# Matrix product with an embedding table, divided by positive row sums

A Trainium2 kernel in raw Bass, and a series of changes to it. Each change is traced through the code, then its result is given.

The 12500 buckets are cut into four quarters of 3125, one per group of 32 partitions, and walked in six looped steps of 448 columns and a last step of 437 that is taken in three column parts for each half of the batch. The SP and Pool queues load x into four tiles; VectorE transposes them in 32×32 blocks into `tt`, while ScalarE adds up the rows through `accum_out` into slots of `partial`, and VectorE adds some columns of the last step. TensorE accumulates the products with the embedding rows in two PSUM banks, one per half. At the end VectorE adds the slots, TensorE folds the quarters and transposes the accumulators back, and VectorE multiplies by the reciprocal and copies where the sum is positive. Semaphores order the engines and the loads: `tile_transposed` and `tile_summed` free an x tile, `half_multiplied` frees `tt` and `et`, and `part_landed` marks the last step's loads of x.

## The reference

~~~python
import numpy as np
import jax
import jax.numpy as jnp
def _softmax(x, axis=-1):
    return jax.nn.softmax(x, axis=axis)
def _gelu(x):
    return jax.nn.gelu(x, approximate=True)
def _silu(x):
    return jax.nn.silu(x)
def _sigmoid(x):
    return jax.nn.sigmoid(x)
def _layernorm(x, axis=-1, eps=1e-05):
    m = jnp.mean(x, axis=axis, keepdims=True)
    v = jnp.var(x, axis=axis, keepdims=True)
    return (x - m) / jnp.sqrt(v + eps)
def _scatter_add(tgt, idx, src, axis=0):
    return tgt.at[idx].add(src)
def _segment_sum(src, seg, n):
    return jax.ops.segment_sum(src, seg, n)
kernel_name = 'mk_rec_standalone_d1_rec_r8_07ea0b'
def setup_inputs(seed: int=0):
    np.random.seed(seed)
    _w = jnp.asarray
    def _rec_inputs():
        import jax
        import jax.numpy as jnp
        _rk = jax.random.key(seed)
        r_inputs = jax.random.uniform(jax.random.fold_in(_rk, 1), (1024, 12500), jnp.float32, 0.0, 1)
        return r_inputs
    r_inputs = _rec_inputs()
    def _L0_rec_setup():
        import jax, jax.numpy as jnp
        import numpy as np
        BATCH = 256
        BUCKETS = 12500
        DIM = 64
        key = jax.random.key(seed)
        k1, k2 = jax.random.split(key)
        inputs = jax.random.uniform(k1, (BATCH, BUCKETS), dtype=jnp.float32)
        embeddings = jax.random.normal(k2, (BUCKETS, DIM), dtype=jnp.float32)
        return {'inputs': inputs, 'embeddings': embeddings}
    _L0_rec_all = _L0_rec_setup()
    _L0_rec_in = {k: v for k, v in _L0_rec_all.items() if k in ('embeddings',)}
    del _L0_rec_all
    return {'r_inputs': r_inputs, 'L0_rec_embeddings': _L0_rec_in['embeddings']}
def reference(r_inputs, L0_rec_embeddings):
    import jax
    import jax.numpy as jnp
    def _L0_rec_ref(inputs, embeddings):
        import jax, jax.numpy as jnp
        import numpy as np
        BATCH = 256
        BUCKETS = 12500
        DIM = 64
        out = jnp.matmul(inputs, embeddings)
        s = jnp.sum(inputs, axis=-1, keepdims=True)
        out = jnp.where(s > 0, out / s, jnp.zeros_like(out))
        return out
    y = _L0_rec_ref(r_inputs, L0_rec_embeddings)
    return y
_drawn_inputs = setup_inputs
def setup_inputs(seed=0):
    import zlib
    import numpy as np
    out = dict(_drawn_inputs(seed))
    spreads = {}
    factors = {}
    for name, (base, spread) in spreads.items():
        noise = np.random.default_rng([zlib.crc32(name.encode()), seed]).standard_normal(out[name].shape)
        drawn = base * np.exp(spread * noise) if base else spread * noise
        out[name] = jnp.asarray(drawn.astype(out[name].dtype))
    for name, factor in factors.items():
        out[name] = (out[name] * factor).astype(out[name].dtype)
    return out
~~~

## The kernel

This version passes the check below.

~~~python
import concourse.bass as bass
from concourse import mybir
from contextlib import ExitStack
def rec_kernel(nc: bass.Bass, x: bass.AP, emb: bass.AP, out: bass.AP):
    fp32 = mybir.dt.float32
    bf16 = mybir.dt.bfloat16
    u32 = mybir.dt.uint32
    ALU = mybir.AluOpType
    ACT = mybir.ActivationFunctionType
    AX = mybir.AxisListType
    BATCH, BUCKETS = x.shape
    DIM = emb.shape[1]
    P = 128
    ROWS = 32
    QUARTERS = P // ROWS
    QCOLS = BUCKETS // QUARTERS
    PAIR = 2 * ROWS
    PAIRS = 7
    CHUNKS = 2 * PAIRS
    COLS = PAIRS * PAIR
    STEPS = -(-QCOLS // COLS)
    LAST = STEPS - 1
    LAST_COLS = QCOLS - LAST * COLS
    LAST_FULL = LAST_COLS // PAIR
    LAST_REST = LAST_COLS % PAIR
    TILES = 4
    GROUPS = BATCH // ROWS // TILES
    TROWS = GROUPS * ROWS
    LOOPED = 6
    PARTS = [(0, 3), (3, 5), (5, 7)]
    SLOTS = STEPS + 2
    assert LOOPED == LAST and LOOPED % 2 == 0 and QCOLS * QUARTERS == BUCKETS
    x_view = x.rearrange("(g r) (i k) -> i r g k", r=ROWS, i=QUARTERS)
    def emb_rows(i, start, pairs):
        a = i * QCOLS + start
        return emb[bass.ds(a, pairs * PAIR), :].rearrange("(q r t) d -> r q (t d)", r=ROWS, t=2)
    ctx = ExitStack()
    with ctx:
        def sb(name, shape, dt=fp32):
            return ctx.enter_context(nc.sbuf_tensor(name, shape, dt))
        def ps(name):
            return ctx.enter_context(nc.psum_tensor(name, [P, 512], fp32))
        def sem(name):
            return ctx.enter_context(nc.semaphore(name))
        x_all = sb("x_all", [P, TILES * GROUPS, COLS])
        xt = [x_all[:, GROUPS * k:GROUPS * (k + 1), :] for k in range(TILES)]
        tt = [sb(f"transposed{k}", [P, CHUNKS, TROWS]) for k in range(TILES)]
        et = [sb(f"emb{n}", [P, PAIRS, 2 * DIM]) for n in range(2)]
        e_last = sb("emb_last", [P, PAIRS, 2 * DIM])
        dump = sb("dump", [P, GROUPS, COLS], bf16)
        table_dump = sb("table_dump", [P, 1])
        partial = sb("partial_sums", [P, SLOTS, TILES * GROUPS])
        quarter_sums = sb("quarter_sums", [P, TILES * GROUPS])
        ident = sb("ident", [P, P])
        fold = sb("fold", [P, ROWS])
        zeros = sb("zeros", [P, TROWS], bf16)
        acc_sb = [sb(f"acc_sb{h}", [P, TROWS]) for h in range(2)]
        rowsum = sb("rowsum", [P, TILES * 2])
        inverse = sb("inverse", [P, TILES * 2])
        positive = sb("positive", [P, TILES * 2], u32)
        scaled = sb("scaled", [P, 4, 2, DIM])
        result = sb("result", [P, 4, 2, DIM])
        acc = [ps(f"acc{h}") for h in range(2)]
        sum_ps = [ps(f"sum_ps{h}") for h in range(2)]
        flip = [ps(f"flip{h}") for h in range(2)]
        x_landed = [[sem(f"x_landed{q}_{k}") for k in range(TILES)] for q in range(2)]
        part_landed = [[sem(f"part_landed{h}_{m}") for m in range(len(PARTS))] for h in range(2)]
        e_landed = [sem(f"e_landed{n}") for n in range(2)]
        e_last_landed = sem("e_last_landed")
        tile_transposed = sem("tile_transposed")
        tile_summed = sem("tile_summed")
        half_multiplied = [sem(f"half_multiplied{h}") for h in range(2)]
        zeros_ready = sem("zeros_ready")
        pads_ready = sem("pads_ready")
        pad_cleared = sem("pad_cleared")
        ident_zeroed = sem("ident_zeroed")
        ident_ready = sem("ident_ready")
        fold_ready = sem("fold_ready")
        quarters_ready = sem("quarters_ready")
        sums_folded = sem("sums_folded")
        scale_ready = sem("scale_ready")
        sums_copied = sem("sums_copied")
        part_summed = sem("part_summed")
        acc_copied = [sem(f"acc_copied{h}") for h in range(2)]
        flipped = sem("flipped")
        slots_zeroed = sem("slots_zeroed")
        result_zeroed = sem("result_zeroed")
        scaled_ready = sem("scaled_ready")
        result_ready = sem("result_ready")
        stored = sem("stored")
        block = ctx.enter_context(nc.Block())
        LOWER, UPPER = (1, 0), (2, 3)
        def tile_landed(eng, k, done):
            eng.wait_ge(x_landed[0][k], done)
            eng.wait_ge(x_landed[1][k], done)
        def held(eng, value):
            return value if isinstance(value, int) else eng.snap(value)
        def load_x(eng, quarters, k, start, cols=COLS):
            for i in quarters:
                eng.dma_start(xt[k][ROWS * i:ROWS * (i + 1), :, 0:cols],
                              x_view[i, :, GROUPS * k:GROUPS * (k + 1), bass.ds(start, cols)]
                              ).then_inc(x_landed[quarters is UPPER][k], 16)
        def part_cols(m):
            q0, q1 = PARTS[m]
            return q0 * PAIR, min(q1 * PAIR, LAST_COLS)
        def load_part(eng, h, m):
            c0, c1 = part_cols(m)
            g = slice(2 * GROUPS * h, 2 * GROUPS * (h + 1))
            for i in range(QUARTERS):
                eng.dma_start(x_all[ROWS * i:ROWS * (i + 1), g, c0:c1],
                              x_view[i, :, g, LAST * COLS + c0:LAST * COLS + c1]
                              ).then_inc(part_landed[h][m], 16)
        FIRST_END, MIDDLE_END = part_cols(0)[1], part_cols(1)[1]
        ACT_SUMS = [(0, 1, 0, LAST, 0, MIDDLE_END),
                    (0, 2, 1, LAST, 0, LAST_COLS),
                    (1, 0, 2, LAST, 0, FIRST_END),
                    (1, 1, 3, LAST, 0, MIDDLE_END),
                    (1, 1, 2, LAST + 1, FIRST_END, MIDDLE_END)]
        DVE_SUMS = [[(0, LAST + 1)],
                    [(2, LAST + 2), (3, LAST + 1)]]
        def load_e(eng, n, start):
            for i in reversed(range(QUARTERS)):
                eng.dma_start(et[n][ROWS * i:ROWS * (i + 1), :, :],
                              emb_rows(i, start, PAIRS)).then_inc(e_landed[n], 16)
        def load_e_last(eng):
            eng.wait_ge(pads_ready, 1)
            for i in range(QUARTERS):
                p = ROWS * i
                start = LAST * COLS
                eng.dma_start(e_last[p:p + ROWS, 0:LAST_FULL, :],
                              emb_rows(i, start, LAST_FULL)).then_inc(e_last_landed, 16)
                row = i * QCOLS + start + LAST_FULL * PAIR
                both = LAST_REST // 2
                eng.dma_start(e_last[p:p + both, LAST_FULL, :],
                              emb[row:row + 2 * both, :].rearrange("(r t) d -> r (t d)", t=2)
                              ).then_inc(e_last_landed, 16)
                if LAST_REST % 2:
                    eng.dma_start(e_last[p + both:p + both + 1, LAST_FULL, 0:DIM],
                                  emb[row + 2 * both:row + 2 * both + 1, :]).then_inc(e_last_landed, 16)
        def slot_free(eng, done):
            eng.wait_ge(tile_transposed, done)
            eng.wait_ge(tile_summed, done)
        def load_last_step(eng, parts):
            for h in range(2):
                slot_free(eng, 4 * (LAST - 1) + 2 * h + 2)
                for m in parts:
                    load_part(eng, h, m)
        E_LAST = 16 * QUARTERS * (2 + LAST_REST % 2)
        @block.sync
        def _(sp):
            load_x(sp, LOWER, 0, 0)
            load_e(sp, 0, 0)
            for k in range(1, TILES):
                load_x(sp, LOWER, k, 0)
            load_e_last(sp)
            def next_step(s, n):
                start = held(sp, (s + 1) * COLS)
                e_free = held(sp, s + 1)
                for k in range(TILES):
                    slot_free(sp, held(sp, 4 * s + k + 1))
                    load_x(sp, LOWER, k, start)
                    if k == 1:
                        sp.wait_ge(half_multiplied[1], e_free)
                        load_e(sp, 1 - n, start)
            with sp.Fori(0, LOOPED // 2 - 1, 1) as two:
                for n in range(2):
                    next_step(two * 2 + n, n)
            next_step(LAST - 2, 0)
            load_last_step(sp, (0, 1))
            out_view = out.rearrange("(h a u p) d -> p h u a d", h=2, a=2, u=2)
            for h in range(2):
                sp.wait_ge(result_ready, h + 1)
                for u in range(2):
                    sp.dma_start(out_view[:, h, u, :, :], result[:, 2 * h + u, :, :]).then_inc(stored, 16)
            sp.wait_ge(stored, 64)
        @block.scalar
        def _(act):
            def sum_columns(k, slot, c0, c1):
                for n in range(GROUPS):
                    last = nc.scalar.activation(dump[:, n, 0:c1 - c0], xt[k][:, n, c0:c1], ACT.Copy,
                                                accum_out=partial[:, bass.ds(slot, 1), GROUPS * k + n])
                last.then_inc(tile_summed, 1)
            act.wait_ge(zeros_ready, 1)
            nc.scalar.activation(table_dump[:], zeros[:, 0:1], ACT.Copy)
            with act.Fori(0, LOOPED, 1) as s:
                landed = held(act, 32 * (s + 1))
                for k in range(TILES):
                    done = held(act, 4 * s + k + 1)
                    tile_landed(act, k, landed)
                    sum_columns(k, s, 0, COLS)
                    act.wait_ge(tile_summed, done)
            act.wait_ge(slots_zeroed, 1)
            for n, (h, m, k, slot, c0, c1) in enumerate(ACT_SUMS):
                act.wait_ge(part_landed[h][m], 64)
                sum_columns(k, slot, c0, c1)
                act.wait_ge(tile_summed, 4 * LAST + 1 + n)
            act.wait_ge(half_multiplied[1], STEPS + 1)
            nc.scalar.copy(acc_sb[1][:], acc[1][:, 0:TROWS]).then_inc(acc_copied[1], 1)
        @block.gpsimd
        def _(pool):
            nc.gpsimd.memset(e_last[:, LAST_FULL, :], 0.0).then_inc(pads_ready, 1)
            for k in range(TILES):
                load_x(pool, UPPER, k, 0)
            nc.gpsimd.memset(zeros[:], 0.0).then_inc(zeros_ready, 1)
            nc.gpsimd.memset(partial[:, STEPS:, :], 0.0).then_inc(slots_zeroed, 1)
            nc.gpsimd.memset(result[:], 0.0).then_inc(result_zeroed, 1)
            nc.gpsimd.memset(ident[:], 0.0).then_inc(ident_zeroed, 1)
            pool.wait_ge(ident_zeroed, 1)
            nc.gpsimd.affine_select(out=ident[:], in_=ident[:], compare_op=ALU.not_equal, fill=1.0, base=0,
                                    pattern=[[-1, P]], channel_multiplier=1).then_inc(ident_ready, 1)
            with pool.Fori(0, LOOPED - 1, 1) as s:
                start = held(pool, (s + 1) * COLS)
                for k in range(TILES):
                    slot_free(pool, held(pool, 4 * s + k + 1))
                    load_x(pool, UPPER, k, start)
            load_last_step(pool, (2,))
        @block.vector
        def _(dve):
            def transpose_tile(k):
                nc.vector.transpose(
                    tt[k][:].rearrange("p j (n c) -> p n j c", c=ROWS),
                    xt[k].rearrange("p n (q r t) -> p (n q) t r", t=2, r=ROWS)).then_inc(tile_transposed, 1)
            def clear_pad(k):
                nc.vector.memset(xt[k][:, :, LAST_COLS:COLS], 0.0).then_inc(pad_cleared, 1)
            dve.wait_ge(ident_ready, 1)
            nc.vector.tensor_reduce(fold[:], ident[:].rearrange("p (i r) -> p r i", r=ROWS),
                                    AX.X, ALU.add).then_inc(fold_ready, 1)
            with dve.Fori(0, LOOPED, 1) as s:
                landed = held(dve, 32 * (s + 1))
                free = held(dve, s + 1)
                for k in range(TILES):
                    tile_landed(dve, k, landed)
                    if k % 2 == 0:
                        dve.wait_ge(half_multiplied[k // 2], free)
                    transpose_tile(k)
            def transpose_part(h, m):
                q0, q1 = PARTS[m]
                dve.wait_ge(part_landed[h][m], 64)
                if m == 0:
                    for k in (2 * h, 2 * h + 1):
                        nc.vector.memset(xt[k][:, :, LAST_COLS:COLS], 0.0).then_inc(pad_cleared, 1)
                    dve.wait_ge(half_multiplied[h], STEPS)
                    dve.wait_ge(pad_cleared, 2 * h + 2)
                for k in (2 * h, 2 * h + 1):
                    for t in range(2):
                        last = nc.vector.transpose(
                            tt[k][:, 2 * q0 + t:2 * q1:2, :].rearrange("p q (n c) -> p n q c", c=ROWS),
                            xt[k][:, :, q0 * PAIR:q1 * PAIR].rearrange("p n (q r t) -> p t n q r",
                                                                       t=2, r=ROWS)[:, t])
                    last.then_inc(tile_transposed, 1)
            def sum_last_part(h):
                c0, c1 = part_cols(2)
                for k, slot in DVE_SUMS[h]:
                    nc.vector.tensor_reduce(partial[:, slot, GROUPS * k:GROUPS * (k + 1)], xt[k][:, :, c0:c1],
                                            AX.X, ALU.add).then_inc(part_summed, 1)
            def sum_steps(h):
                g = slice(16 * h, 16 * h + 16)
                nc.vector.tensor_reduce(quarter_sums[:, g], partial[:, :, g].rearrange("p s g -> p g s"),
                                        AX.X, ALU.add).then_inc(quarters_ready, 1)
            def per_block(t, h):
                v = t[:, 4 * h:4 * h + 4].rearrange("p (a u) -> p u a", a=2)
                return v.unsqueeze(3).broadcast_to((P, 2, 2, DIM))
            def scales(h):
                b = slice(4 * h, 4 * h + 4)
                dve.wait_ge(sums_folded, h + 1)
                nc.vector.tensor_copy(rowsum[:, b], sum_ps[h][:, b]).then_inc(sums_copied, 1)
                dve.wait_ge(sums_copied, h + 1)
                nc.vector.tensor_scalar(positive[:, b], rowsum[:, b], 0.0, None, ALU.is_gt).then_inc(scale_ready, 1)
                nc.vector.reciprocal(inverse[:, b], rowsum[:, b]).then_inc(scale_ready, 1)
            def finish(h):
                blocks = slice(2 * h, 2 * h + 2)
                dve.wait_ge(scale_ready, 2 * h + 2)
                dve.wait_ge(flipped, h + 1)
                nc.vector.tensor_tensor(
                    scaled[:, blocks, :, :],
                    flip[h][:, 0:2 * P].rearrange("p (u a d) -> p u a d", u=2, a=2),
                    per_block(inverse, h), ALU.mult).then_inc(scaled_ready, 1)
                dve.wait_ge(scaled_ready, h + 1)
                if h == 0:
                    dve.wait_ge(result_zeroed, 1)
                nc.vector.copy_predicated(result[:, blocks, :, :], per_block(positive, h),
                                          scaled[:, blocks, :, :]).then_inc(result_ready, 1)
            for m in range(len(PARTS)):
                transpose_part(0, m)
            dve.wait_ge(slots_zeroed, 1)
            sum_last_part(0)
            transpose_part(1, 0)
            dve.wait_ge(half_multiplied[0], STEPS + 1)
            nc.vector.tensor_copy(acc_sb[0][:], acc[0][:, 0:TROWS]).then_inc(acc_copied[0], 1)
            transpose_part(1, 1)
            transpose_part(1, 2)
            dve.wait_ge(tile_summed, 4 * LAST + 2)
            dve.wait_ge(part_summed, 1)
            sum_steps(0)
            sum_last_part(1)
            dve.wait_ge(tile_summed, 4 * LAST + len(ACT_SUMS))
            dve.wait_ge(part_summed, 3)
            sum_steps(1)
            scales(0)
            finish(0)
            scales(1)
            finish(1)
        @block.tensor
        def _(pe):
            def multiply(h, e, chunks=range(CHUNKS), final=False):
                for j in chunks:
                    for a in range(2):
                        mm = nc.tensor.matmul(acc[h][64 * a:64 * a + 64, 0:TROWS],
                                              e[:, j // 2, DIM * (j % 2):DIM * (j % 2 + 1)],
                                              tt[2 * h + a][:, j, :],
                                              start=False, stop=final and j == CHUNKS - 1)
                return mm
            pe.wait_ge(zeros_ready, 1)
            for h in range(2):
                for a in range(2):
                    mm = nc.tensor.matmul(acc[h][64 * a:64 * a + 64, 0:TROWS], zeros[:, 0:DIM], zeros[:],
                                          start=True, stop=False)
                mm.then_inc(half_multiplied[h], 1)
            with pe.Fori(0, LOOPED // 2, 1) as two:
                for n in range(2):
                    pe.wait_ge(e_landed[n], 64 * two + 64)
                    for h in range(2):
                        pe.wait_ge(tile_transposed, 8 * two + (4 * n + 2 * h + 2))
                        multiply(h, et[n]).then_inc(half_multiplied[h], 1)
            def fold_sums(h):
                pe.wait_ge(quarters_ready, h + 1)
                by_part = quarter_sums[:].rearrange("p (b w) -> p w b", w=4)
                for w in range(4):
                    mm = nc.tensor.matmul(sum_ps[h][ROWS * w:ROWS * (w + 1), 4 * h:4 * h + 4], fold[:],
                                          by_part[:, w, 4 * h:4 * h + 4], start=True, stop=True)
                mm.then_inc(sums_folded, 1)
            def flip_half(h):
                pe.wait_ge(acc_copied[h], 1)
                for u in range(2):
                    mm = nc.tensor.transpose(flip[h][:, P * u:P * (u + 1)],
                                             acc_sb[h][:, P * u:P * (u + 1)], ident[:])
                mm.then_inc(flipped, 1)
            pe.wait_ge(e_last_landed, E_LAST)
            pe.wait_ge(fold_ready, 1)
            for h in range(2):
                for m, (q0, q1) in enumerate(PARTS):
                    pe.wait_ge(tile_transposed, 4 * LAST + 6 * h + 2 * (m + 1))
                    last = multiply(h, e_last, range(2 * q0, 2 * q1), final=m == len(PARTS) - 1)
                    if (h, m) == (1, 0):
                        flip_half(0)
                last.then_inc(half_multiplied[h], 1)
            fold_sums(0)
            fold_sums(1)
            flip_half(1)
_INS = ["r_inputs", "L0_rec_embeddings"]
_OUTS = [((1024, 64), "float32")]
def kernel(**inputs):
    import numpy as _np
    import concourse.bacc as _bacc
    from concourse import mybir as _mybir
    from concourse.bass_utils import run_bass_kernel_spmd as _run
    nc = _bacc.Bacc("TRN2", target_bir_lowering=False, num_devices=1)
    arrays, args = {}, []
    for name in _INS:
        a = _np.ascontiguousarray(inputs[name])
        arrays[f"in_{name}_dram"] = a
        args.append(nc.dram_tensor(f"in_{name}_dram", a.shape, _mybir.dt.from_np(a.dtype), kind="ExternalInput").ap())
    for i, (shape, dtype) in enumerate(_OUTS):
        dt = _mybir.dt.from_np(_np.dtype(dtype))
        args.append(nc.dram_tensor(f"out_{i}_dram", shape, dt, kind="ExternalOutput").ap())
    rec_kernel(nc, *args)
    r = _run(nc, [arrays], core_ids=[0])
    got = tuple(r.results[0][f"out_{i}_dram"] for i in range(len(_OUTS)))
    return got[0]
~~~

## The check

Each version is built for the chip and then run in the instruction-level simulator with its race detector on. The run must end, and the outputs must be finite and agree with the reference within bounds. A version can fail by a data race (a PSUM bank conflict among them), a semaphore race, a deadlock, NaN or inf, wrong values, a read of memory that it has not written, or a refusal by the build. The simulator fills memory that was never written with NaN and refuses most reads of bytes that still belong to an earlier tile.

## Change 1, to the kernel above

~~~diff
--- before.py
+++ after.py
@@ -27,7 +27,7 @@
     GROUPS = BATCH // ROWS // TILES
     TROWS = GROUPS * ROWS
     LOOPED = 6
-    PARTS = [(0, 3), (3, 5), (5, 7)]
+    PARTS = [(4, 7), (0, 2), (2, 4)]
     SLOTS = STEPS + 2
     assert LOOPED == LAST and LOOPED % 2 == 0 and QCOLS * QUARTERS == BUCKETS
     x_view = x.rearrange("(g r) (i k) -> i r g k", r=ROWS, i=QUARTERS)
@@ -64,7 +64,8 @@
         sum_ps = [ps(f"sum_ps{h}") for h in range(2)]
         flip = [ps(f"flip{h}") for h in range(2)]
         x_landed = [[sem(f"x_landed{q}_{k}") for k in range(TILES)] for q in range(2)]
-        part_landed = [[sem(f"part_landed{h}_{m}") for m in range(len(PARTS))] for h in range(2)]
+        part_landed = [[[sem(f"part_landed{q}_{h}_{m}") for m in range(len(PARTS))] for h in range(2)]
+                       for q in range(2)]
         e_landed = [sem(f"e_landed{n}") for n in range(2)]
         e_last_landed = sem("e_last_landed")
         tile_transposed = sem("tile_transposed")
@@ -93,6 +94,9 @@
         def tile_landed(eng, k, done):
             eng.wait_ge(x_landed[0][k], done)
             eng.wait_ge(x_landed[1][k], done)
+        def part_in(eng, h, m):
+            eng.wait_ge(part_landed[0][h][m], 32)
+            eng.wait_ge(part_landed[1][h][m], 32)
         def held(eng, value):
             return value if isinstance(value, int) else eng.snap(value)
         def load_x(eng, quarters, k, start, cols=COLS):
@@ -103,21 +107,22 @@
         def part_cols(m):
             q0, q1 = PARTS[m]
             return q0 * PAIR, min(q1 * PAIR, LAST_COLS)
-        def load_part(eng, h, m):
+        def load_part(eng, quarters, h, m):
             c0, c1 = part_cols(m)
             g = slice(2 * GROUPS * h, 2 * GROUPS * (h + 1))
-            for i in range(QUARTERS):
+            for i in quarters:
                 eng.dma_start(x_all[ROWS * i:ROWS * (i + 1), g, c0:c1],
                               x_view[i, :, g, LAST * COLS + c0:LAST * COLS + c1]
-                              ).then_inc(part_landed[h][m], 16)
-        FIRST_END, MIDDLE_END = part_cols(0)[1], part_cols(1)[1]
-        ACT_SUMS = [(0, 1, 0, LAST, 0, MIDDLE_END),
-                    (0, 2, 1, LAST, 0, LAST_COLS),
-                    (1, 0, 2, LAST, 0, FIRST_END),
-                    (1, 1, 3, LAST, 0, MIDDLE_END),
-                    (1, 1, 2, LAST + 1, FIRST_END, MIDDLE_END)]
-        DVE_SUMS = [[(0, LAST + 1)],
-                    [(2, LAST + 2), (3, LAST + 1)]]
+                              ).then_inc(part_landed[quarters is UPPER][h][m], 16)
+        ROW = (0, LAST_COLS)
+        ACT_SUMS = [(0, 0, 0, LAST, part_cols(0)),
+                    (0, 1, 0, LAST + 1, part_cols(1)),
+                    (0, 2, 1, LAST, ROW),
+                    (1, 0, 2, LAST, part_cols(0)),
+                    (1, 0, 3, LAST, part_cols(0)),
+                    (1, 1, 2, LAST + 1, part_cols(1)),
+                    (1, 1, 3, LAST + 1, part_cols(1))]
+        DVE_SUMS = [[0], [2, 3]]
         def load_e(eng, n, start):
             for i in reversed(range(QUARTERS)):
                 eng.dma_start(et[n][ROWS * i:ROWS * (i + 1), :, :],
@@ -140,11 +145,11 @@
         def slot_free(eng, done):
             eng.wait_ge(tile_transposed, done)
             eng.wait_ge(tile_summed, done)
-        def load_last_step(eng, parts):
+        def load_last_step(eng, quarters):
             for h in range(2):
                 slot_free(eng, 4 * (LAST - 1) + 2 * h + 2)
-                for m in parts:
-                    load_part(eng, h, m)
+                for m in range(len(PARTS)):
+                    load_part(eng, quarters, h, m)
         E_LAST = 16 * QUARTERS * (2 + LAST_REST % 2)
         @block.sync
         def _(sp):
@@ -166,7 +171,7 @@
                 for n in range(2):
                     next_step(two * 2 + n, n)
             next_step(LAST - 2, 0)
-            load_last_step(sp, (0, 1))
+            load_last_step(sp, LOWER)
             out_view = out.rearrange("(h a u p) d -> p h u a d", h=2, a=2, u=2)
             for h in range(2):
                 sp.wait_ge(result_ready, h + 1)
@@ -190,8 +195,8 @@
                     sum_columns(k, s, 0, COLS)
                     act.wait_ge(tile_summed, done)
             act.wait_ge(slots_zeroed, 1)
-            for n, (h, m, k, slot, c0, c1) in enumerate(ACT_SUMS):
-                act.wait_ge(part_landed[h][m], 64)
+            for n, (h, m, k, slot, (c0, c1)) in enumerate(ACT_SUMS):
+                part_in(act, h, m)
                 sum_columns(k, slot, c0, c1)
                 act.wait_ge(tile_summed, 4 * LAST + 1 + n)
             act.wait_ge(half_multiplied[1], STEPS + 1)
@@ -213,7 +218,7 @@
                 for k in range(TILES):
                     slot_free(pool, held(pool, 4 * s + k + 1))
                     load_x(pool, UPPER, k, start)
-            load_last_step(pool, (2,))
+            load_last_step(pool, UPPER)
         @block.vector
         def _(dve):
             def transpose_tile(k):
@@ -235,7 +240,7 @@
                     transpose_tile(k)
             def transpose_part(h, m):
                 q0, q1 = PARTS[m]
-                dve.wait_ge(part_landed[h][m], 64)
+                part_in(dve, h, m)
                 if m == 0:
                     for k in (2 * h, 2 * h + 1):
                         nc.vector.memset(xt[k][:, :, LAST_COLS:COLS], 0.0).then_inc(pad_cleared, 1)
@@ -250,8 +255,8 @@
                     last.then_inc(tile_transposed, 1)
             def sum_last_part(h):
                 c0, c1 = part_cols(2)
-                for k, slot in DVE_SUMS[h]:
-                    nc.vector.tensor_reduce(partial[:, slot, GROUPS * k:GROUPS * (k + 1)], xt[k][:, :, c0:c1],
+                for k in DVE_SUMS[h]:
+                    nc.vector.tensor_reduce(partial[:, LAST + 2, GROUPS * k:GROUPS * (k + 1)], xt[k][:, :, c0:c1],
                                             AX.X, ALU.add).then_inc(part_summed, 1)
             def sum_steps(h):
                 g = slice(16 * h, 16 * h + 16)
@@ -308,7 +313,7 @@
                         mm = nc.tensor.matmul(acc[h][64 * a:64 * a + 64, 0:TROWS],
                                               e[:, j // 2, DIM * (j % 2):DIM * (j % 2 + 1)],
                                               tt[2 * h + a][:, j, :],
-                                              start=False, stop=final and j == CHUNKS - 1)
+                                              start=False, stop=final and j == chunks[-1])
                 return mm
             pe.wait_ge(zeros_ready, 1)
             for h in range(2):
~~~

The change reorders PARTS, splits each last-step load between the SP and Pool queues by quarter with a part_landed semaphore per queue, and redistributes the last-step row sums. Two things are to be checked: whether the tile_summed wait before sum_steps(0) covers every ACT_SUMS entry of the first half, and whether the pad columns of xt are zero before the part holding them is transposed.

With `LAST` equal to 6, ScalarE's loop brings `tile_summed` to 24: six trips of four tiles. Each `ACT_SUMS` entry then adds one, on the last of its eight activations. Three entries have h equal to 0: two for tile 0, in slots 6 and 7, and `(0, 2, 1, LAST, ROW)` for tile 1, which writes slot 6 of groups 8 to 15 and raises the count to 27.

VectorE passes `dve.wait_ge(tile_summed, 4 * LAST + 2)` at 26. Its next wait, on `part_summed`, counts VectorE's own reduction of tile 0. Then `sum_steps(0)` reads `partial[:, :, g]` for groups 0 to 15 over all nine slots. The third entry can still be writing slot 6 of groups 8 to 15, so this read is not ordered after that write.

The pad is columns 437 to 447, and `PARTS[0]` of (4, 7) spans 256 to 447. `transpose_part(h, 0)` clears both tiles and waits for `pad_cleared` at 2 or 4 before transposing, so the pad is zero. The data race on `partial` remains.

Verdict: it fails with a data race.

Result: the version failed with a data race.

~~~text
RaceCondition: Single-core race (core 0)
READ(partial_sums) without proper synchronization with prior op WRITE(partial_sums) which is Activation instruction #210, but this READ is only synchronized with Activation instructions through #209.
Prior Instruction I-586 : ACT Activation wait:S[part_landed1_0_2]>=32 out=[dt.bfloat16@dump_set:[[3584, 128], [1, 437]], dt.float32@partial_sums_set+200:[[288, 128], [32, 1]]] in=[dt.float32@x_all_set+3584:[[14336, 128], [1, 437]], 0, 1, 0] func=ActivationFunctionType.Copy 
Current Instruction I-824 : DVE TensorReduce wait:S[part_summed]>=1 out=[dt.float32@quarter_sums_set:[[32, 128], [1, 16]]] in=[dt.float32@partial_sums_set:[[288, 128], [1, 16], [32, 9]]] op=AluOpType.add axis=AxisListType.X  update:S[quarters_ready]++1
~~~

## Change 2, to the kernel above

This one passes the check and is taken as given; a later change starts from it.

~~~diff
--- before.py
+++ after.py
@@ -27,7 +27,7 @@
     GROUPS = BATCH // ROWS // TILES
     TROWS = GROUPS * ROWS
     LOOPED = 6
-    PARTS = [(0, 3), (3, 5), (5, 7)]
+    PARTS = [(4, 7), (0, 2), (2, 4)]
     SLOTS = STEPS + 2
     assert LOOPED == LAST and LOOPED % 2 == 0 and QCOLS * QUARTERS == BUCKETS
     x_view = x.rearrange("(g r) (i k) -> i r g k", r=ROWS, i=QUARTERS)
@@ -64,7 +64,8 @@
         sum_ps = [ps(f"sum_ps{h}") for h in range(2)]
         flip = [ps(f"flip{h}") for h in range(2)]
         x_landed = [[sem(f"x_landed{q}_{k}") for k in range(TILES)] for q in range(2)]
-        part_landed = [[sem(f"part_landed{h}_{m}") for m in range(len(PARTS))] for h in range(2)]
+        part_landed = [[[sem(f"part_landed{q}_{h}_{m}") for m in range(len(PARTS))] for h in range(2)]
+                       for q in range(2)]
         e_landed = [sem(f"e_landed{n}") for n in range(2)]
         e_last_landed = sem("e_last_landed")
         tile_transposed = sem("tile_transposed")
@@ -93,6 +94,9 @@
         def tile_landed(eng, k, done):
             eng.wait_ge(x_landed[0][k], done)
             eng.wait_ge(x_landed[1][k], done)
+        def part_in(eng, h, m):
+            eng.wait_ge(part_landed[0][h][m], 32)
+            eng.wait_ge(part_landed[1][h][m], 32)
         def held(eng, value):
             return value if isinstance(value, int) else eng.snap(value)
         def load_x(eng, quarters, k, start, cols=COLS):
@@ -103,21 +107,23 @@
         def part_cols(m):
             q0, q1 = PARTS[m]
             return q0 * PAIR, min(q1 * PAIR, LAST_COLS)
-        def load_part(eng, h, m):
+        def load_part(eng, quarters, h, m):
             c0, c1 = part_cols(m)
             g = slice(2 * GROUPS * h, 2 * GROUPS * (h + 1))
-            for i in range(QUARTERS):
+            for i in quarters:
                 eng.dma_start(x_all[ROWS * i:ROWS * (i + 1), g, c0:c1],
                               x_view[i, :, g, LAST * COLS + c0:LAST * COLS + c1]
-                              ).then_inc(part_landed[h][m], 16)
-        FIRST_END, MIDDLE_END = part_cols(0)[1], part_cols(1)[1]
-        ACT_SUMS = [(0, 1, 0, LAST, 0, MIDDLE_END),
-                    (0, 2, 1, LAST, 0, LAST_COLS),
-                    (1, 0, 2, LAST, 0, FIRST_END),
-                    (1, 1, 3, LAST, 0, MIDDLE_END),
-                    (1, 1, 2, LAST + 1, FIRST_END, MIDDLE_END)]
-        DVE_SUMS = [[(0, LAST + 1)],
-                    [(2, LAST + 2), (3, LAST + 1)]]
+                              ).then_inc(part_landed[quarters is UPPER][h][m], 16)
+        ROW = (0, LAST_COLS)
+        ACT_SUMS = [(0, 0, 0, LAST, part_cols(0)),
+                    (0, 1, 0, LAST + 1, part_cols(1)),
+                    (0, 2, 1, LAST, ROW),
+                    (1, 0, 2, LAST, part_cols(0)),
+                    (1, 0, 3, LAST, part_cols(0)),
+                    (1, 1, 2, LAST + 1, part_cols(1)),
+                    (1, 1, 3, LAST + 1, part_cols(1))]
+        FIRST_HALF_SUMS = 3
+        DVE_SUMS = [[0], [2, 3]]
         def load_e(eng, n, start):
             for i in reversed(range(QUARTERS)):
                 eng.dma_start(et[n][ROWS * i:ROWS * (i + 1), :, :],
@@ -140,11 +146,11 @@
         def slot_free(eng, done):
             eng.wait_ge(tile_transposed, done)
             eng.wait_ge(tile_summed, done)
-        def load_last_step(eng, parts):
+        def load_last_step(eng, quarters):
             for h in range(2):
                 slot_free(eng, 4 * (LAST - 1) + 2 * h + 2)
-                for m in parts:
-                    load_part(eng, h, m)
+                for m in range(len(PARTS)):
+                    load_part(eng, quarters, h, m)
         E_LAST = 16 * QUARTERS * (2 + LAST_REST % 2)
         @block.sync
         def _(sp):
@@ -190,8 +196,8 @@
                     sum_columns(k, s, 0, COLS)
                     act.wait_ge(tile_summed, done)
             act.wait_ge(slots_zeroed, 1)
-            for n, (h, m, k, slot, c0, c1) in enumerate(ACT_SUMS):
-                act.wait_ge(part_landed[h][m], 64)
+            for n, (h, m, k, slot, (c0, c1)) in enumerate(ACT_SUMS):
+                part_in(act, h, m)
                 sum_columns(k, slot, c0, c1)
                 act.wait_ge(tile_summed, 4 * LAST + 1 + n)
             act.wait_ge(half_multiplied[1], STEPS + 1)
@@ -213,7 +219,7 @@
                 for k in range(TILES):
                     slot_free(pool, held(pool, 4 * s + k + 1))
                     load_x(pool, UPPER, k, start)
-            load_last_step(pool, (2,))
+            load_last_step(pool, UPPER)
         @block.vector
         def _(dve):
             def transpose_tile(k):
@@ -235,7 +241,7 @@
                     transpose_tile(k)
             def transpose_part(h, m):
                 q0, q1 = PARTS[m]
-                dve.wait_ge(part_landed[h][m], 64)
+                part_in(dve, h, m)
                 if m == 0:
                     for k in (2 * h, 2 * h + 1):
                         nc.vector.memset(xt[k][:, :, LAST_COLS:COLS], 0.0).then_inc(pad_cleared, 1)
@@ -250,8 +256,8 @@
                     last.then_inc(tile_transposed, 1)
             def sum_last_part(h):
                 c0, c1 = part_cols(2)
-                for k, slot in DVE_SUMS[h]:
-                    nc.vector.tensor_reduce(partial[:, slot, GROUPS * k:GROUPS * (k + 1)], xt[k][:, :, c0:c1],
+                for k in DVE_SUMS[h]:
+                    nc.vector.tensor_reduce(partial[:, LAST + 2, GROUPS * k:GROUPS * (k + 1)], xt[k][:, :, c0:c1],
                                             AX.X, ALU.add).then_inc(part_summed, 1)
             def sum_steps(h):
                 g = slice(16 * h, 16 * h + 16)
@@ -289,7 +295,7 @@
             nc.vector.tensor_copy(acc_sb[0][:], acc[0][:, 0:TROWS]).then_inc(acc_copied[0], 1)
             transpose_part(1, 1)
             transpose_part(1, 2)
-            dve.wait_ge(tile_summed, 4 * LAST + 2)
+            dve.wait_ge(tile_summed, 4 * LAST + FIRST_HALF_SUMS)
             dve.wait_ge(part_summed, 1)
             sum_steps(0)
             sum_last_part(1)
@@ -308,7 +314,7 @@
                         mm = nc.tensor.matmul(acc[h][64 * a:64 * a + 64, 0:TROWS],
                                               e[:, j // 2, DIM * (j % 2):DIM * (j % 2 + 1)],
                                               tt[2 * h + a][:, j, :],
-                                              start=False, stop=final and j == CHUNKS - 1)
+                                              start=False, stop=final and j == chunks[-1])
                 return mm
             pe.wait_ge(zeros_ready, 1)
             for h in range(2):
~~~

## Change 3, on top of change 2

This one passes the check and is taken as given; a later change starts from it.

~~~diff
--- before.py
+++ after.py
@@ -172,7 +172,7 @@
                 for n in range(2):
                     next_step(two * 2 + n, n)
             next_step(LAST - 2, 0)
-            load_last_step(sp, (0, 1))
+            load_last_step(sp, LOWER)
             out_view = out.rearrange("(h a u p) d -> p h u a d", h=2, a=2, u=2)
             for h in range(2):
                 sp.wait_ge(result_ready, h + 1)
~~~

## Change 4, to the kernel above

~~~diff
--- before.py
+++ after.py
@@ -235,14 +235,15 @@
                     transpose_tile(k)
             def transpose_part(h, m):
                 q0, q1 = PARTS[m]
-                dve.wait_ge(part_landed[h][m], 64)
                 if m == 0:
+                    slot_free(dve, 4 * (LAST - 1) + 2 * h + 2)
                     for k in (2 * h, 2 * h + 1):
                         nc.vector.memset(xt[k][:, :, LAST_COLS:COLS], 0.0).then_inc(pad_cleared, 1)
                     dve.wait_ge(half_multiplied[h], STEPS)
                     dve.wait_ge(pad_cleared, 2 * h + 2)
-                for k in (2 * h, 2 * h + 1):
-                    for t in range(2):
+                dve.wait_ge(part_landed[h][m], 64)
+                for t in range(2):
+                    for k in (2 * h, 2 * h + 1):
                         last = nc.vector.transpose(
                             tt[k][:, 2 * q0 + t:2 * q1:2, :].rearrange("p q (n c) -> p n q c", c=ROWS),
                             xt[k][:, :, q0 * PAIR:q1 * PAIR].rearrange("p n (q r t) -> p t n q r",
~~~

The change moves the pad memsets ahead of the part_landed wait, behind a slot_free call, and makes t the outer loop of the transposes in transpose_part. Two things are to be checked: whether slot_free orders the memset of xt after every earlier access to those pad columns, and whether each tile_transposed count that PE awaits implies that both tiles' transposes of the part are complete.

The pad, columns 437 to 447 of `xt[k]`, was last filled by step 5's `load_x` and read by that step's `transpose_tile` and `sum_columns`, both over 448 columns. `slot_free` waits for `tile_transposed` and `tile_summed` at 22 for h of 0 and 24 for h of 1, which are the counts of tiles 1 and 3 in step 5. The transposes had themselves waited for the load. The last step's DMAs stop before column 437, because `part_cols` caps at `LAST_COLS`, so the memset touches none of their bytes.

Each part issues four transposes, and `last` is now tile 2h + 1 at the end of each t, giving two increments. PE waits for 26, 28 and 30, then 32, 34 and 36: always a part's second increment, carried by its fourth transpose. The Trainium skill, under "PSUM — Partial Sum Buffer", calls VectorE's queue strict FIFO and says an attached update fires on completion, so both tiles are done at that count. The `part_landed` wait for 64, four DMAs of 16, still precedes the transposes.

Verdict: it passes the check.

Result: the version passed the check.

## Change 5, on top of change 3

~~~diff
--- before.py
+++ after.py
@@ -27,7 +27,7 @@
     GROUPS = BATCH // ROWS // TILES
     TROWS = GROUPS * ROWS
     LOOPED = 6
-    PARTS = [(4, 7), (0, 2), (2, 4)]
+    PARTS = [(0, 3), (3, 5), (5, 7)]
     SLOTS = STEPS + 2
     assert LOOPED == LAST and LOOPED % 2 == 0 and QCOLS * QUARTERS == BUCKETS
     x_view = x.rearrange("(g r) (i k) -> i r g k", r=ROWS, i=QUARTERS)
~~~

The change sets PARTS to [(0, 3), (3, 5), (5, 7)] and leaves the rest of the code as it is. Two things are to be checked: whether ACT_SUMS and DVE_SUMS, through part_cols, count every last-step column of each tile exactly once in partial, and whether the pad columns of xt are zero before the part containing them is transposed.

`part_cols` now gives columns 0 to 191, 192 to 319 and 320 to 436. For tiles 0, 2 and 3, `ACT_SUMS` puts part 0 in slot 6 and part 1 in slot 7, and `sum_last_part` reduces part 2 into slot 8. Tile 1 is summed over `ROW`, columns 0 to 436, into slot 6; its slots 7 and 8 keep the zeros of Pool's memset. Each column counts once. The `ROW` entry follows ScalarE's `part_in` waits for parts 0, 1 and 2 of the first half, so all its columns are in. It raises `tile_summed` to 27, the value of `4 * LAST + FIRST_HALF_SUMS`.

The pad, columns 437 to 447, lies in `PARTS[2]`, (5, 7). `transpose_part(h, 0)` clears it on both tiles of the half and waits for `pad_cleared` at 2 or 4. The calls with m of 2 come later in VectorE's program, behind that wait, so they transpose zeros. The last step's loads end before column 437 and do not overwrite the pad.

Verdict: it passes the check.

Result: the version passed the check.
